# A change to a kernel

A Trainium2 kernel in Tile. Each change is traced through the code before it is run; then its result is given, and at the end why.

## The inputs

From the reference program:

~~~python
kernel_name = 'mk_xattn_seq_d2_seqx_r4_242e9b'
~~~

The reference program's inputs, by name, type and shape:

~~~text
x: float32 [2, 1024, 256]
ctx_1024: float32 [2, 64, 256]
mask_BxS2_ik0: int32 [2, 64]
L0_xattn_sa_ln_g: float32 [256]
L0_xattn_sa_ln_b: float32 [256]
L0_xattn_sa_in_w: float32 [768, 256]
L0_xattn_sa_in_b: float32 [768]
L0_xattn_sa_out_w: float32 [256, 256]
L0_xattn_sa_out_b: float32 [256]
L0_xattn_ca_q_ln_g: float32 [256]
L0_xattn_ca_q_ln_b: float32 [256]
L0_xattn_ca_kv_ln_g: float32 [256]
L0_xattn_ca_kv_ln_b: float32 [256]
L0_xattn_ca_in_w: float32 [768, 256]
L0_xattn_ca_in_b: float32 [768]
L0_xattn_ca_out_w: float32 [256, 256]
L0_xattn_ca_out_b: float32 [256]
L0_xattn_moe_ln_g: float32 [256]
L0_xattn_moe_ln_b: float32 [256]
L0_xattn_router_w: float32 [8, 256]
L0_xattn_router_b: float32 [8]
L0_xattn_e_fc1_w: float32 [8, 1024, 256]
L0_xattn_e_fc1_b: float32 [8, 1024]
L0_xattn_e_fc2_w: float32 [8, 256, 1024]
L0_xattn_e_fc2_b: float32 [8, 256]
L1_xattn_ln0_w: float32 [256]
L1_xattn_ln0_b: float32 [256]
L1_xattn_qkv_w: float32 [768, 256]
L1_xattn_sa_proj_w: float32 [256, 256]
L1_xattn_ln1_w: float32 [256]
L1_xattn_ln1_b: float32 [256]
L1_xattn_q_w: float32 [256, 256]
L1_xattn_k_w: float32 [256, 256]
L1_xattn_v_w: float32 [256, 256]
L1_xattn_ca_proj_w: float32 [256, 256]
L1_xattn_ln2_w: float32 [256]
L1_xattn_ln2_b: float32 [256]
L1_xattn_fc1_w: float32 [1024, 256]
L1_xattn_fc1_b: float32 [1024]
L1_xattn_fc2_w: float32 [256, 1024]
L1_xattn_fc2_b: float32 [256]
~~~

## The kernel

This version passes the check below. Parts that the changes do not touch are left out, as marked.

~~~python
from contextlib import ExitStack
import concourse.bass as bass
import concourse.tile as tile
from concourse import mybir
from concourse.masks import make_identity
from concourse._compat import with_exitstack
F32 = mybir.dt.float32
I32 = mybir.dt.int32
U32 = mybir.dt.uint32
AF = mybir.ActivationFunctionType
ALU = mybir.AluOpType
AX = mybir.AxisListType
PSUM = bass.MemoryType.PSUM
ENG = mybir.EngineType
P = 128
B, S, D, H, DH = 2, 1024, 256, 16, 16
SK = 64
E, DFF = 8, 1024
NT = B * S // P
TB = S // P
HP = H * 32
# ... lines 22 to 27 stand in the diff
NSLOT = 2 * B * S // 256 + E - 1
NMORE = NSLOT - E
PART = B * S
NROWS = 18 * 1024
M_TOK, M_E0, M_G0, M_G1 = range(4)
WIDE = D + 4
LNS = ["sa", "cq", "ckv", "moe", "ln0", "ln1", "ln2"]
C_LN = {n: 4 * i for i, n in enumerate(LNS)}
C_Q = [28 + 8 * i for i in range(4)]
C_K = [32 + 8 * i for i in range(4)]
# ... lines 38 to 44 left out
C_RB = 131
C_VB = 132
NCOL = 137
R_SEL = 0
NROW = 128
W_O, W_V, W_Q, W_K = 0, 512, 1024, 1536
NSELF = 2048
X_Q, NCROSS = 512, 1536
X_K, X_V, NCTX = 0, 1024, 1536
# ... lines 54 to 62 stand in the diff
    def add(self, steps, cost, **k):
        self.tasks.append(Task(steps, cost, **k))
    def advance(self, t, cell=0):
        cost = next(t.steps, None)
# ... lines 67 to 73 stand in the diff
        return cost
    def step(self, cell):
        while True:
            able = [t for t in self.tasks if t.first <= cell and self.made.issuperset(t.after)]
# ... lines 78 to 84 stand in the diff
        for t in sorted(self.tasks, key=lambda t: t.last):
            cost += max(0.0, t.left)
            most = max(most, cost / max(1, t.last - cell))
        return most
    def until(self, mark):
        for t in [t for t in self.tasks if t.mark == mark]:
            for m in t.after:
                self.until(m)
# ... lines 93 to 104 stand in the diff
    tc: tile.TileContext,
    x_in: bass.AP,
    ctx_in: bass.AP,
    mask_in: bass.AP,
# ... lines 109 to 118 left out
):
    nc = tc.nc
    const = ctx.enter_context(tc.tile_pool(name="const", bufs=1))
    wpool = ctx.enter_context(tc.tile_pool(name="wpool", bufs=1))
    small = ctx.enter_context(tc.tile_pool(name="small", bufs=2))
    psum = ctx.enter_context(tc.tile_pool(name="psum", bufs=1, space=PSUM))
    ctx.enter_context(
# ... lines 126 to 128 left out
    free = list(range(8))
    def bank():
        i = free.pop(0)
        return i, banks[:, i, :]
# ... lines 133 to 135 left out
    cols = const.tile([P, NCOL], F32, name="cols")
# ... lines 137 to 141 left out
        of, n, tag = (cross_w, NCROSS, "wc") if i % 2 else (self_w, NSELF, "ws")
# ... lines 143 to 145 left out
    nc.sync.dma_start(out=cols, in_=cols_in)
    load_x(1)
    load_attention(0)
    obs = [small.tile([P, D], F32, tag="xn", name=f"ob{i}", bufs=6) for i in range(2)]
# ... lines 150 to 155 left out
    mask_i = const.tile([1, B * SK], I32, name="mask_i")
    nc.sync.dma_start(out=mask_i, in_=mask_in)
    rw = const.tile([P, 2, E], F32, name="rw")
    nc.sync.dma_start(out=rw, in_=router_w)
    tri = const.tile([P, P], F32, name="tri")
    nc.sync.dma_start(out=tri, in_=tri_in)
    ident = const.tile([P, P], F32, name="ident")
    make_identity(nc, ident)
# ... lines 164 to 167 left out
    spread = [const.tile([P, 4, P], F32, name=f"spread{i}") for i in range(2)]
    spread_c = const.tile([P, 4, P], F32, name="spread_c")
    for t in (*spread, spread_c):
# ... lines 171 to 175 left out
    mask_f = const.tile([1, B * SK], F32, name="mask_f")
    bias_out = [const.tile([P, D], F32, name=f"bias_out{i}") for i in range(2)]
    kbd = const.tile([P, 4, B, 4 * SK], F32, name="kbd")
    vbd = const.tile([P, B, H // 2, 64], F32, name="vbd")
    nc.gpsimd.memset(kbd, 0.0)
    nc.gpsimd.memset(vbd, 0.0)
    for u in range(2):
        half = slice(SK * u, SK * (u + 1))
        nc.gpsimd.memset(
            vbd[half].rearrange("p b r c -> p (b r) c")[:, :, 32 * u + DH : 32 * u + 32], 1.0
        )
    def statistics(src, nt, tag):
        st = small.tile([P, 8, 6], F32, tag="st", name=f"st_{tag}", bufs=4)
        mv = small.tile([P, 8, 2], F32, tag="mv", name=f"mv_{tag}", bufs=6)
        rs = small.tile([P, 8], F32, tag="rs", name=f"rs_{tag}", bufs=6)
        for t in range(nt):
# ... lines 192 to 201 stand in the diff
        for t in pair:
            xn = small.tile([P, D], F32, tag="xn", name=f"xn_{tag}{t}", bufs=6)
            nc.vector.tensor_scalar(
                xn, src(t), mv[:, t, 0:1], rs[:, t : t + 1], ALU.subtract, ALU.mult
            )
            xns.append(xn)
        return xns
    def turned(xns):
        i, tp = bank()
        tp = tp.rearrange("p (k n) -> p k n", k=2)
        for n, xn in enumerate(xns):
            for k in range(2):
                nc.tensor.transpose(tp[:, k, n * P : (n + 1) * P], xn[:, k * P : (k + 1) * P], ident)
        return i, tp
    def affine(dst, i, tp, ln):
        c = C_LN[ln]
        for k in range(2):
            nc.scalar.activation(
                dst[:, k, :], tp[:, k, :], AF.Identity,
                bias=cols[:, c + 2 + k : c + 3 + k], scale=cols[:, c + k : c + k + 1],
            )
        free.append(i)
# ... lines 224 to 234 stand in the diff
            i, tp = turned(xns)
            affine(dst[:, :, t0 * P : (t0 + 2) * P], i, tp, ln)
            yield 1.0
    def add_bias(first, nt, bias):
        for t0 in range(first, first + nt, 2):
            xb = x_sb[:, t0 : t0 + 2, :]
            nc.gpsimd.tensor_tensor(xb, xb, bias.unsqueeze(1).to_broadcast([P, 2, D]), ALU.add)
    def project_task(src, w, first, t0, n):
        i, p = bank()
        p = p.rearrange("p (c d) -> p c d", d=D)
        for c in range(n):
            for k in range(2):
                nc.tensor.matmul(
                    p[:, c, :],
                    lhsT=src[:, k, (t0 + c) * P : (t0 + c + 1) * P],
# ... lines 250 to 253 left out
        xb = x_sb[:, first : first + n, :]
        nc.vector.tensor_tensor(xb, xb, p[:, :n, :], ALU.add)
        free.append(i)
        yield 2.0
    def fold_bias(i):
        w = weights[i]
        vbc = small.tile([P, 2, P], F32, tag="xn", name=f"vbc{i}", bufs=6)
        c = C_VB + 2 * i
        nc.vector.tensor_copy(vbc, cols[:, c : c + 2].unsqueeze(2).to_broadcast([P, 2, P]))
        n, pb = bank()
# ... lines 264 to 274 left out
    def compact(o, dst, sm, at):
        for j in range(4):
            nc.sync.dma_start(
                out=dst[at + DH * j : at + DH * (j + 1), :], in_=o[32 * j : 32 * j + DH, :]
# ... lines 279 to 291 left out
    def divide(dst, by):
        nc.gpsimd.tensor_tensor(dst, dst, by, ALU.mult)
    def self_attention(layer, tail, extra, when_ready):
        att = 2 * layer
        w = weights[att]
        names = f"s{layer}"
        opool = tail.enter_context(tc.tile_pool(name=f"opool{layer}", bufs=2))
        vpool = tail.enter_context(tc.tile_pool(name=f"vpool{layer}", bufs=2))
        pools = ExitStack()
        qpool = pools.enter_context(tc.tile_pool(name=f"qpool{layer}", bufs=1, side="right"))
        KS = [qpool.tile([P, S], F32, name=f"KS{layer}{i}") for i in range(NK)]
        QS = [qpool.tile([P, 512], F32, name=f"QS{layer}{i}") for i in range(4)]
        for i in range(NK):
            nc.gpsimd.tensor_copy(KS[i], cols[:, C_ONE : C_ONE + 1].to_broadcast([P, S]))
            if i < 4:
                nc.gpsimd.memset(QS[i], 0.0)
        stream, later = Stream(), {}
        def at_cell(cell, go):
            later.setdefault(cell, []).append(go)
        extra(stream, vpool, at_cell)
        ncell = 64 * B
        xT, V, ot, sums, acc = {}, {}, {}, {}, {}
        QB, mx = {}, {}
        exps = {}
        now = [-99]
        def norm(b):
            xT[b] = vpool.tile([P, 2, S], F32, tag="xT", name=f"xT_{names}{b}", bufs=1)
            yield from norm_task(
                b * TB, TB, "sa" if layer == 0 else "ln0", xT[b], f"{names}{b}"
            )
            if layer == 0:
# ... lines 323 to 325 left out
        def values(b):
            V[b] = vpool.tile([P, TB, H, VW], F32, tag="v", name=f"v_{names}{b}")
            nc.gpsimd.memset(V[b].rearrange("p c h d -> p (c h) d")[:, :, DH:], 1.0)
            for c0 in range(0, TB, 2):
                i, p = bank()
                p = p.rearrange("p (c d) -> p c d", d=D)
                for n in range(2):
                    for k in range(2):
                        nc.tensor.matmul(
                            p[:, n, :],
                            lhsT=xT[b][:, k, (c0 + n) * P : (c0 + n + 1) * P],
# ... lines 337 to 344 left out
                free.append(i)
                yield 2.0
        def project_heads(b, pair, blks, at, bias, tag):
            stage = qpool.tile(
                [P, 512 * len(blks)], F32, tag=tag, name=f"{tag}_{names}{b}{pair}{blks[0]}"
            )
            for n, blk in enumerate(blks):
                i, p = bank()
                for k in range(2):
                    nc.tensor.matmul(
                        p,
                        lhsT=w[:, at + k * D + pair * P : at + k * D + (pair + 1) * P],
                        rhs=xT[b][:, k, blk * 512 : (blk + 1) * 512],
# ... lines 358 to 360 left out
                nc.scalar.activation(
                    stage[:, 512 * n : 512 * (n + 1)], p, AF.Identity,
                    bias=cols[:, bias + pair : bias + pair + 1],
                )
                free.append(i)
                yield stage
        def spread_head(dst, stage, j, queue):
            queue.dma_start(
                out=dst[32 * (j % 4) : 32 * (j % 4) + DH, :], in_=stage[DH * j : DH * (j + 1), :]
            )
# ... lines 371 to 389 stand in the diff
            for sk in project_heads(0, 0, (0, 1), W_K, C_K[att], "stk"):
                pass
            for j in range(8):
# ... lines 393 to 395 left out
        def add_heads(h):
            if h == 0:
                stream.add(first_heads(), 5.2, mark=("Q", 0), after=[("norm", 0)])
                return
            b, qh, g = h // 8, h // 4 % 2, h % 4
            last = 8 * h - LEAD - 4
            if qh == 0:
                first = -99 if b == 0 else 8 * (4 + 4 * b + g + 1 - NK) + 10
                stream.add(
                    keys(b, g // 2), 3.6, first=first, last=last, mark=("K", h),
                    after=[("norm", b)],
                )
            stream.add(
                queries(b, qh, g // 2), 1.8, first=8 * (h - 3) if h >= 4 else -99,
                last=last, mark=("Q", h), after=[("norm", b)],
            )
        def need_heads(h):
            if h % 2 == 0:
                if h // 4 % 2 == 0 and h > 0:
                    stream.until(("K", h))
                stream.until(("Q", h))
        def largest(h):
            mxp = spread[h % 2]
            n, mt = bank()
            for i in range(4):
                nc.tensor.transpose(mt[:, i * P : (i + 1) * P], mxp[:, i, :], ident)
            QB[h] = qpool.tile([P, 512], F32, tag="qb", name=f"qb_{names}{h}", bufs=2)
            nc.vector.tensor_tensor(QB[h], QS[h % 4], mt, ALU.subtract)
            free.append(n)
            yield 0.75
        def finish(h, cell):
            b, qh, g = h // 8, h // 4 % 2, h % 4
            if g == 0:
                ot[b, qh] = opool.tile([P, 2, 512], F32, tag="ot", name=f"ot_{names}{b}{qh}")
            if g % 2 == 0:
                sums[g // 2] = small.tile([P, 32], F32, tag="sums", name=f"sums_{names}{h}")
            sm = sums[g // 2]
            dst = ot[b, qh][:, g // 2, :]
            compact(acc.pop(h), dst, sm, 64 * (g % 2))
            if g % 2 == 1:
                by = opool.tile([P, 512], F32, tag="by", name=f"by_{names}{h}", bufs=1)
                made = []
                at_cell(cell + 1, lambda: made.append(invert(sm)))
                at_cell(cell + 2, lambda: spread_out(made[0], by))
                at_cell(cell + 3, lambda: divide(dst, by))
                if g == 3:
                    at_cell(cell + 4, lambda: project(b, qh))
        def project(b, qh):
            def go():
# ... lines 445 to 451 stand in the diff
            K = KS[(4 * b + g) % NK]
            i, sc = bank()
            if kind == "a":
                qc, kh = divmod(n, 2)
                r = slice(32 * j, 32 * j + DH)
                if h not in mx:
                    mx[h] = small.tile([P, 4, 4, 2], F32, tag="mx", name=f"mx_{names}{h}", bufs=3)
# ... lines 459 to 472 left out
            def drain():
                pt = qpool.tile([P, 512], F32, tag="p1", name=f"pt_{names}{cell}{j}", bufs=12)
                nc.scalar.activation(pt, sc, AF.Exp, scale=SCALE)
                exps[cell, j] = pt
            return i, drain
        def slot(parts):
            drains = [score(*p) for p in parts]
            for i, drain in drains[::2] + drains[1::2] if len(parts) == 4 else drains:
                drain()
                free.append(i)
        def product(cell):
            h, kc = divmod(cell, 8)
            b, g = h // 8, h % 4
            if kc == 0:
                stream.until(("values", b))
            n, o = bank()
            for c in (0, 1):
                for j in range(4):
                    nc.tensor.matmul(
                        o[32 * j : 32 * j + VW, :],
                        lhsT=V[b][:, kc + c, 4 * g + j, :],
                        rhs=exps.pop((cell + c, j)),
# ... lines 495 to 504 left out
            free.append(n)
            if kc == TB - 2:
                at_cell(cell + 4, lambda: finish(h, cell + 4))
        folded = [fold_bias(i) for i in range(2)] if layer == 0 else None
        stream.add(norm(0), 4.0, mark=("norm", 0))
        stream.until(("norm", 0))
        add_heads(0)
        need_heads(0)
        stream.add(values(0), 8.0, last=0, mark=("values", 0), after=[("norm", 0)])
# ... lines 514 to 516 left out
        stream.add(norm(1), 4.0, first=30, last=64 - LEAD - 16, mark=("norm", 1))
        for h in range(8, 16, 2):
            add_heads(h)
        stream.add(
            values(1), 8.0, first=34, last=62, mark=("values", 1),
            after=[("norm", 1)] + (["filled"] if layer == 0 else []),
        )
        owed = 0.0
        for cell in range(-LEAD, ncell + 2):
            now[0] = cell
# ... lines 527 to 535 left out
            elif s or a:
                slot(s + a)
            if ahead % 8 == 7 and has_a:
                h = ahead // 8
                nc.vector.tensor_reduce(spread[h % 2][:, :, DH::32], mx.pop(h), AX.X, ALU.max)
                stream.add(largest(h), 0.75, first=cell + 1, last=cell + 2, mark=("QB", h))
            if (cell + 1) % 8 == 0 and 0 <= cell + 1 < ncell:
                stream.until(("QB", (cell + 1) // 8))
            for go in later.pop(cell, []):
                go()
            owed = min(owed, 3.0) + max(stream.pace(cell), 0.0 if has_a and has_b else 2.0)
# ... lines 547 to 550 left out
            elif cell < 0 and cell % 2 == 0:
                continue
            most = 3.0 if cell >= 0 else 4.0
            while owed > 0.6 and most > 0.0:
                cost = stream.step(cell)
                if cost is None:
                    break
                owed -= cost
                most -= cost
        pools.close()
        return stream, later
    def context_load(layer, pool):
        w = pool.tile([P, NCTX], F32, tag="cq", name=f"w_ctx{layer}")
        nc.sync.dma_start(out=w, in_=ctx_w[layer])
        c = pool.tile([P, B, D], F32, tag="cx", name=f"ctx{layer}")
# ... lines 566 to 570 left out
    def context_task(layer, w, c, pool):
        att = 2 * layer + 1
        kv = pool.tile([P, 2, B * P], F32, tag="p1", name=f"kvT{layer}", bufs=4)
# ... lines 574 to 581 stand in the diff
            affine(kv, i, tp, "ckv")
        else:
            i, tp = turned([src(t) for t in range(B)])
            nc.scalar.copy(kv, tp)
            free.append(i)
        yield 1.0
        yield 0.0
        i, pk = bank()
        pk = pk.rearrange("p (g b k) -> p g b k", g=4, b=B)
        for g in range(4):
            for k in range(2):
                nc.tensor.matmul(
                    pk[:, g],
                    lhsT=w[:, X_K + k * HP + g * P : X_K + k * HP + (g + 1) * P],
                    rhs=kv[:, k, :].rearrange("p (b c) -> p b c", b=B)[:, :, :SK],
                    start=(k == 0),
                    stop=(k == 1 and layer == 0),
                )
            if layer == 1:
                nc.tensor.matmul(
                    pk[:, g], lhsT=rows[:, R_SEL : R_SEL + P],
                    rhs=mask_f.rearrange("p (b c) -> p b c", b=B), start=False, stop=True,
# ... lines 604 to 606 left out
        for g in range(4):
            for j in range(4):
                r = slice(32 * j, 32 * j + 32)
                nc.scalar.activation(
                    kbd[r, g, :, SK * j : SK * (j + 1)], pk[r, g], AF.Identity,
                    bias=cols[r, C_K[att] + g : C_K[att] + g + 1],
                )
            yield 0.3
        free.append(i)
        i, pv = bank()
        pv = pv.rearrange("p (b d) -> p b d", b=B)
        for b in range(B):
            for k in range(2):
                nc.tensor.matmul(
                    pv[:, b, :],
                    lhsT=kv[:, k, b * P : (b + 1) * P],
# ... lines 623 to 627 left out
        for u in range(2):
            half = slice(SK * u, SK * (u + 1))
            for b in range(B):
                nc.scalar.copy(
                    vbd[half, b, :, 32 * u : 32 * u + DH],
                    pv[half, b, :].rearrange("p (r v d) -> p r v d", v=2, d=DH)[:, :, u, :],
                )
        free.append(i)
        yield 0.5
    CROSS = 30.0
    def cross_task(layer, b, qh, pool):
        att = 2 * layer + 1
        w = weights[att]
        first = b * TB + 4 * qh
        name = f"c{layer}{b}{qh}"
        xT = pool.tile([P, 2, 512], F32, tag="cx", name=f"xT_{name}")
# ... lines 644 to 650 stand in the diff
            for k in range(2):
                nc.tensor.matmul(
                    p,
                    lhsT=w[:, X_Q + k * HP + g * P : X_Q + k * HP + (g + 1) * P],
                    rhs=xT[:, k, :],
                    start=(k == 0),
                    stop=(k == 1),
                )
            nc.scalar.activation(
                q[:, g, :], p, AF.Identity, bias=cols[:, C_Q[att] + g : C_Q[att] + g + 1]
            )
            free.append(i)
            yield 1.72
        mxp = spread_c
        for gp in range(2):
            for t in range(4):
                i, p = bank()
                p = p.rearrange("p (g n) -> p g n", g=2)
                for n in range(2):
                    g = 2 * gp + n
# ... lines 671 to 677 left out
                nc.vector.tensor_reduce(
                    mxp[:, t, :].rearrange("p (j r) -> p r j", r=32)[
# ... lines 680 to 682 left out
                    AX.X,
                    ALU.max,
                )
# ... lines 686 to 692 stand in the diff
        mts = pool.tile([P, 512], F32, tag="osb", name=f"mts_{name}", bufs=2)
        nc.scalar.copy(mts, mt)
        free.append(i)
# ... lines 696 to 702 stand in the diff
        ]
        def scores(g):
            pts = []
            got = [bank() for _ in range(2)]
            for r in range(2):
                half = slice(64 * r, 64 * (r + 1))
# ... lines 709 to 715 left out
            for r in range(2):
                pt = pool.tile([P, 512], F32, tag="p1", name=f"pt_{name}{g}{r}", bufs=4)
                nc.scalar.activation(pt, got[r][1], AF.Exp, scale=SCALE)
                free.append(got[r][0])
                pts.append(pt)
            return pts
        def product(g, pts):
            i, o = bank()
# ... lines 724 to 731 left out
            osb = pool.tile([P, 512], F32, tag="osb", name=f"osb_{name}{g}", bufs=2)
            nc.scalar.copy(osb, o)
            free.append(i)
            return lambda: compact(osb, ot[:, g // 2, :], sums[g // 2], 64 * (g % 2))
        todo, made, by = [], {}, {}
        def turn(n, step):
            if step == 0:
                made[n] = invert(sums[n])
            elif step == 1:
                by[n] = pool.tile([P, 512], F32, tag="by", name=f"by_{name}{n}")
                spread_out(made[n], by[n])
            else:
                divide(ot[:, n, :], by[n])
        held = None
        for g in range(5):
            if g < 4:
                pts = scores(g)
            if todo:
                todo.pop(0)()
            if held is not None:
                todo.append(product(*held))
            held = (g, pts)
# ... lines 754 to 770 stand in the diff
    results = tc.dram_tile([2 * B * S + NROWS, D], F32, name="results")
    def apart(group, ins):
        tc.declare_no_dep(ins.ins, group=group, reason="distinct rows")
        tc.add_to_no_dep_group(group, ins.ins)
    def fill(t, n):
        half = t[:, 4 * (n % 2) : 4 * (n % 2) + 4, :]
        if n < 2:
            nc.gpsimd.memset(half[:, :, :], 0.0)
            nc.gpsimd.memset(half[:, :, D + M_E0], -1.0)
            nc.gpsimd.tensor_scalar(
                half[:, :, D + M_TOK], cols[:, C_FILL : C_FILL + 4], 512.0 * n, None, ALU.add
# ... lines 782 to 788 left out
            in_=half.rearrange("p n c -> p (n c)"),
        )
    def dispatch_task(unit, pool):
# ... lines 792 to 835 stand in the diff
        hots = [pool.tile([P, 4, E], F32, tag=f"hot{k}", name=f"hot{k}_{name}") for k in range(2)]
        for k in range(2):
            hot = hots[k]
            nc.vector.tensor_reduce(mx[:, k, :], lg, AX.X, ALU.max)
            nc.vector.tensor_tensor(hot, lg, mx[:, k, :].unsqueeze(2).to_broadcast(shape), ALU.is_equal)
            nc.vector.tensor_tensor(hot, hot, desc_b, ALU.mult)
# ... lines 842 to 848 stand in the diff
                    xd[:, :, D + M_E0], first, -1.0, float(E), ALU.mult, ALU.add
                )
        h0, h1 = [h.rearrange("p t e -> p e t") for h in hots]
        chosen = small.tile([P, E, 4], F32, tag="chosen", name=f"chosen_{name}")
        upto = small.tile([P, E, 4], F32, tag="upto", name=f"upto_{name}")
        before = small.tile([P, E, 4], F32, tag="before", name=f"before_{name}")
# ... lines 855 to 865 left out
            nc.vector.tensor_copy(inside, upto[:, :, 3])
        else:
            nc.vector.tensor_tensor(
# ... lines 869 to 875 stand in the diff
        nc.tensor.matmul(
            pk, lhsT=ones, rhs=before.rearrange("p e t -> p (e t)"), start=False, stop=True
        )
        ga = small.tile([P, 2, 4], F32, tag="ga", name=f"ga_{name}")
        nc.vector.tensor_tensor(ga[:, 1, :], mx[:, 1, :], mx[:, 0, :], ALU.subtract)
        nc.scalar.activation(ga[:, 1, :], ga[:, 1, :], AF.Exp)
        place = small.tile([P, E, 4], F32, tag="place", name=f"place_{name}")
        nc.vector.tensor_tensor(
            place,
            pk.rearrange("p (e t) -> p e t", e=E),
            cols[:, C_BASE : C_BASE + E].unsqueeze(2).to_broadcast([P, E, 4]),
            ALU.add,
        )
        free.append(i)
        nc.vector.tensor_scalar(ga[:, 0, :], ga[:, 1, :], 1.0, None, ALU.add)
        nc.vector.reciprocal(ga[:, 0, :], ga[:, 0, :])
        nc.vector.tensor_copy(xd[:, :, D + M_G0], ga[:, 0, :])
# ... lines 893 to 899 stand in the diff
            nc.vector.tensor_tensor(mine, hots[k], place.rearrange("p e t -> p t e"), ALU.mult)
# ... lines 901 to 907 stand in the diff
                    "sorted",
                    nc.gpsimd.indirect_dma_start(
                        out=sorted_rows[:, :],
# ... lines 911 to 916 left out
    def slots():
        i, pn = bank()
        nc.tensor.matmul(pn[:, :E], lhsT=ones, rhs=inside, start=True, stop=True)
# ... lines 920 to 926 stand in the diff
            cols[:, C_TILE : C_TILE + E].unsqueeze(1).to_broadcast([P, E, E]),
            ALU.is_gt,
        )
        nt = small.tile([P, E], F32, tag="ntl", name="ntl")
# ... lines 931 to 937 stand in the diff
            over, number.unsqueeze(2).to_broadcast(shape), upto.unsqueeze(1).to_broadcast(shape), ALU.is_ge
        )
        who = const.tile([P, NMORE], F32, name="who")
        nc.vector.tensor_reduce(who, over, AX.X, ALU.add)
        si = const.tile([P, 2, NMORE], I32, name="si")
        row = const.tile([P, NMORE], F32, name="row")
        nc.vector.tensor_scalar(row, who, float(E - 1), None, ALU.min)
        nc.vector.tensor_copy(si[:, 0, :], row)
        nc.vector.tensor_tensor(over, over, nt.unsqueeze(1).to_broadcast(shape), ALU.mult)
        nc.vector.tensor_reduce(row, over, AX.X, ALU.add)
# ... lines 948 to 956 left out
    def mixture(slotw, early):
        load_attention(2)
        pools = ExitStack()
        epool = pools.enter_context(tc.tile_pool(name="epool", bufs=2))
        rows_of, w_of = {}, dict(enumerate(early))
        si = who = None
        def number(i, s, low, top):
            return nc.values_load(
# ... lines 965 to 968 left out
                skip_runtime_bounds_check_because="made from counts that add up to 4096",
# ... lines 970 to 973 left out
        def load_rows(s):
            xs = epool.tile([P, 2, WIDE], F32, tag="xs", name=f"xs_{s}", bufs=3)
# ... lines 976 to 980 left out
        def turn(s):
            xs = rows_of.pop(s)
            i, tp = bank()
            tp = tp.rearrange("p (k n) -> p k n", k=2)
            for k in range(2):
                for h in range(2):
                    nc.tensor.transpose(
                        tp[:, k, h * P : (h + 1) * P], xs[:, h, k * P : (k + 1) * P], ident
                    )
            xT = epool.tile([P, 2, 256], F32, tag="xsT", name=f"xsT_{s}")
            affine(xT, i, tp, "moe")
            other = small.tile([P, 2], F32, tag="other", name=f"other_{s}")
# ... lines 993 to 996 left out
            to = small.tile([P, 2], U32, tag="to", name=f"to_{s}", bufs=4)
            tof = small.tile([P, 2], F32, tag="tof", name=f"tof_{s}")
            nc.vector.scalar_tensor_tensor(
                tof, other, float(B * S), xs[:, :, D + M_TOK], ALU.mult, ALU.add
            )
            nc.vector.tensor_copy(to, tof)
            gate = small.tile([P, 2], F32, tag="gate", name=f"gate_{s}", bufs=4)
# ... lines 1004 to 1006 left out
            return xT, to, gate
        def first(s, xT, between):
            w = w_of[s]
            h1 = epool.tile([P, 8, 256], F32, tag="h1", name=f"h1_s{s}")
            for f0 in range(0, 8, 2):
                i, ph = bank()
# ... lines 1013 to 1061 left out
        held = None
        for s in range(NSLOT):
            xT, to, gate = turned
            nxt = {}
            def between():
                if s + 1 < NSLOT:
                    nxt["t"] = turn(s + 1)
            h1 = first(s, xT, between)
            if s == 0:
                si, who = slots()
            if held is not None:
                second(*held)
# ... lines 1074 to 1077 left out
            held = (s, h1, to, gate)
            turned = nxt.get("t")
        second(*held)
        ys = []
        for blk in range(4):
            for k in range(2):
                y = epool.tile([P, 4, D], F32, tag="y", name=f"y_{blk}{k}", bufs=8)
                r = k * B * S + blk * 512
# ... lines 1086 to 1088 left out
                ys.append(y)
        for blk in range(4):
            xb = x_sb[:, 4 * blk : 4 * blk + 4, :]
            for k in range(2):
                nc.vector.tensor_tensor(xb, xb, ys[2 * blk + k], ALU.add)
        pools.close()
    def forward_norm(blk, hT, w2):
        yield from norm_task(4 * blk, 4, "ln2", hT, f"f{blk}")
        add_bias(4 * blk, 4, w2[:, W_B2 - W_2 : W_B2 - W_2 + D])
    def forward_task(blk, hT, w1, w2, pool):
        name = f"f{blk}"
        h1 = pool.tile([P, 8, 512], F32, tag="fh", name=f"h1_{name}")
        for f in range(8):
            i, ph = bank()
            for k in range(2):
                at = W_1 + k * DFF + f * P
                nc.tensor.matmul(
                    ph, lhsT=w1[:, at : at + P], rhs=hT[:, k, :], start=(k == 0), stop=(k == 1)
                )
            at = W_B1 - W_2 + f
            nc.scalar.activation(h1[:, f, :], ph, AF.Gelu, bias=w2[:, at : at + 1])
            free.append(i)
            yield 1.72
        for t0 in range(0, 4, 2):
            i, py = bank()
            py = py.rearrange("p (h d) -> p h d", d=D)
            for n in range(2):
                t = t0 + n
                for f in range(8):
                    nc.tensor.matmul(
                        py[:, n, :],
                        lhsT=h1[:, f, t * P : (t + 1) * P],
                        rhs=w2[:, f * D : (f + 1) * D],
# ... lines 1122 to 1126 left out
            at = 4 * blk + t0
            nc.vector.tensor_tensor(x_sb[:, at : at + 2, :], x_sb[:, at : at + 2, :], py, ALU.add)
            free.append(i)
            nc.sync.dma_start(out=out_view[:, at : at + 2, :], in_=x_sb[:, at : at + 2, :])
            yield 2.0
    def prepare(folded):
        nc.vector.tensor_copy(mask_f, mask_i)
        nc.vector.tensor_scalar(mask_f, mask_f, -1.0, 40000.0, ALU.add, ALU.mult)
        nc.vector.tensor_scalar(desc, cols[:, C_IOTA : C_IOTA + E], -1.0, float(E), ALU.mult, ALU.add)
# ... lines 1136 to 1141 stand in the diff
        w, c = context_load(layer, cpool)
        made = []
        def extra(stream, vpool, at_cell):
            if layer == 0:
# ... lines 1146 to 1148 left out
                    at_cell(n - 6, lambda n=n: fill(t, n))
                at_cell(nfill - 6, lambda: stream.made.add("filled"))
            else:
                at_cell(104, lambda: made.extend(forward_weights(vpool)))
# ... lines 1153 to 1166 stand in the diff
    def forward_weights(pool):
        w1 = pool.tile([P, W_2], F32, tag="xT", name="w_ff1", bufs=1)
        nc.sync.dma_start(out=w1, in_=ff_w[E, :, :W_2])
# ... lines 1170 to 1190 stand in the diff
    with ExitStack() as tail:
        stream, later, made = block(1, tail)
        w1, w2 = made
        fpool = tail.enter_context(tc.tile_pool(name="fpool", bufs=1, side="right"))
# ... lines 1195 to 1207 stand in the diff
    l0 = {k[len("L0_xattn_") :]: v for k, v in a.items() if k.startswith("L0_xattn_")}
    l1 = {k[len("L1_xattn_") :]: v for k, v in a.items() if k.startswith("L1_xattn_")}
    f32 = np.float32
    def heads_out(w):
# ... lines 1212 to 1251 left out
    cols = np.zeros((P, NCOL), f32)
    lns = {
        "sa": (l0["sa_ln_g"], l0["sa_ln_b"]),
        "cq": (l0["ca_q_ln_g"], l0["ca_q_ln_b"]),
        "ckv": (l0["ca_kv_ln_g"], l0["ca_kv_ln_b"]),
        "moe": (l0["moe_ln_g"], l0["moe_ln_b"]),
        "ln0": (l1["ln0_w"], l1["ln0_b"]),
        "ln1": (l1["ln1_w"], l1["ln1_b"]),
        "ln2": (l1["ln2_w"], l1["ln2_b"]),
    }
    for n, (g, b) in lns.items():
        cols[:, C_LN[n] : C_LN[n] + 2] = g.reshape(2, P).T
        cols[:, C_LN[n] + 2 : C_LN[n] + 4] = b.reshape(2, P).T
    def head_columns(bias, places):
        t = np.zeros((4, 4, 32), f32)
        if bias is not None:
            t[..., :DH] = bias.reshape(4, 4, DH)
# ... lines 1269 to 1274 left out
    cols[:, C_Q[0] : C_Q[0] + 2] = s_b[0].reshape(2, P).T
    cols[:, C_K[0] : C_K[0] + 2] = s_b[1].reshape(2, P).T
    for i, q, k in ((1, c_b[0], c_b[1]), (3, None, None)):
        cols[:, C_Q[i] : C_Q[i] + 4] = head_columns(q, lambda g: [DH + 4] if i == 3 else [])
        cols[:, C_K[i] : C_K[i] + 4] = head_columns(k, lambda g: [DH + g])
    cols[:, C_ONE] = np.arange(P) % 32 == DH
    cols[:, C_VB : C_VB + 2] = s_b[2].reshape(2, P).T
    cols[:, C_VB + 2 : C_VB + 4] = c_b[2].reshape(2, P).T
    cols[:, C_IOTA : C_IOTA + E] = np.arange(E, dtype=f32)
    cols[:, C_BASE : C_BASE + E] = PART * np.arange(E, dtype=f32)
    cols[:, C_TOK : C_TOK + NT] = P * np.arange(NT)[None, :] + np.arange(P)[:, None]
    cols[:, C_FILL : C_FILL + 4] = B * S + 4 * np.arange(P)[:, None] + np.arange(4)[None, :]
# ... lines 1287 to 1328 left out
~~~

## The check

Each version is built for the chip and then run in the instruction-level simulator with its race detector on. The run must end, and the outputs must be finite and agree with the reference within bounds. A version can fail by a data race, a semaphore race, a deadlock, NaN or inf, wrong values, a read of memory that it has not written, or a refusal by the build. The simulator fills memory that was never written with NaN and refuses most reads of bytes that still belong to an earlier tile. Tile gives a tile its slot at its first write; tiles of one tag take their slots in the order in which the code first writes them, while other ready work may be reordered; a deadlock over slots is found when the kernel is built.

## Change 1, to the kernel above

~~~diff
--- before.py
+++ after.py
@@ -22,6 +22,8 @@
 SCALE = 0.25
 EPS = 1e-5
 LEAD = 10
+CELL = 2.9
+DUE = [[100, 150, 190, 999], [68, 102, 136, 999]]
 VW = 20
 NK = 5
 NPAIR = 2 * 2 * B * 2 * 2
@@ -54,9 +56,9 @@
 W_1, W_2, W_B2, W_B1 = 0, 2048, 4096, 4352
 NFF = 4360
 class Task:
-    def __init__(self, steps, cost, first=-99, last=9999, mark=None, after=()):
+    def __init__(self, steps, cost, first=-99, last=9999, mark=None, after=(), rank=0):
         self.steps, self.left, self.first, self.last = steps, cost, first, last
-        self.mark, self.after = mark, after
+        self.mark, self.after, self.rank = mark, after, rank
 class Stream:
     def __init__(self):
         self.tasks, self.made = [], set()
@@ -67,7 +69,7 @@
         if cost is None:
             self.tasks.remove(t)
             self.made.add(t.mark)
-        elif cost == 0.0:
+        elif cost <= 0.0:
             t.first = max(t.first, cell + 1)
         else:
             t.left -= cost
@@ -78,7 +80,7 @@
             if not able:
                 return None
             cost = self.advance(min(able, key=lambda t: t.last), cell)
-            if cost:
+            if cost and cost > 0.0:
                 return cost
     def pace(self, cell):
         most, cost = 0.0, 0.0
@@ -93,12 +95,24 @@
             while t in self.tasks:
                 self.advance(t)
         assert mark in self.made, mark
-    def finish(self):
-        while self.tasks:
-            able = [t for t in self.tasks if self.made.issuperset(t.after)]
-            assert able
-            for t in able:
-                self.advance(t)
+    def rest(self, later, cell, mark=None):
+        now, ready = 0.0, {}
+        while (self.tasks or later) and mark not in self.made:
+            for c in sorted(later):
+                if (c - cell) * CELL <= now:
+                    for go in later.pop(c):
+                        go()
+            tasks = [t for t in self.tasks if self.made.issuperset(t.after)]
+            able = [t for t in tasks if ready.get(t, 0.0) <= now]
+            if able:
+                t = max(able, key=lambda t: (t.rank, -t.last))
+                cost = self.advance(t)
+                if cost is not None:
+                    now += max(0.0, cost)
+                    ready[t] = now - min(0.0, cost)
+            else:
+                now = min([ready[t] for t in tasks] + [(c - cell) * CELL for c in later])
+        return now
 @with_exitstack
 def two_blocks(
     ctx: ExitStack,
@@ -192,10 +206,11 @@
             nc.vector.bn_stats(st[:, t, :], src(t))
             nc.vector.bn_aggr(mv[:, t, :], st[:, t, :])
             if t % 2 == 1:
-                yield mv, rs
+                yield -1.2
         nc.scalar.activation(rs[:, :nt], mv[:, :nt, 1], AF.Sqrt, bias=eps)
         nc.vector.reciprocal(rs[:, :nt], rs[:, :nt])
-        yield mv, rs
+        yield -1.6
+        return mv, rs
     def center(src, pair, held, tag):
         mv, rs = held
         xns = []
@@ -224,11 +239,10 @@
     def norm_task(first, nt, ln, dst, tag):
         def src(t):
             return x_sb[:, first + t, :]
-        for held in statistics(src, nt, tag):
-            yield 0.0
+        held = yield from statistics(src, nt, tag)
         nxt = center(src, (0, 1), held, tag)
         for t0 in range(0, nt, 2):
-            yield 0.0
+            yield -1.0
             xns, nxt = nxt, None
             if t0 + 2 < nt:
                 nxt = center(src, (t0 + 2, t0 + 3), held, tag)
@@ -371,19 +385,19 @@
         def keys(b, pair):
             for stage in project_heads(b, pair, (0, 1), W_K, C_K[att], "stk"):
                 yield 1.72
-            yield 0.0
+            yield -1.0
             for j in range(8):
                 spread_head(KS[(4 * b + 2 * pair + j // 4) % NK], stage, j, nc.sync)
                 if j == 3:
-                    yield 0.0
+                    yield -2.0
         def queries(b, qh, pair):
             for stage in project_heads(b, pair, (qh,), W_Q, C_Q[att], "stq"):
                 yield 1.72
-            yield 0.0
+            yield -1.0
             for j in range(8):
                 spread_head(QS[2 * pair + j // 4], stage, j, nc.sync)
                 if j == 3:
-                    yield 0.0
+                    yield -2.0
         def first_heads():
             for sq in project_heads(0, 0, (0,), W_Q, C_Q[att], "stq"):
                 pass
@@ -445,7 +459,7 @@
                 for t0 in range(0, 4, 2):
                     yield from project_task(ot[b, qh], w, b * TB + 4 * qh + t0, t0, 2)
                 when_ready(b, qh, stream, now[0])
-            stream.add(go(), 4.0, last=now[0] + 4)
+            stream.add(go(), 4.0, last=now[0] + 4, rank=2 * b + qh)
         def score(kind, cell, j):
             h, n = divmod(cell, 8)
             b, g = h // 8, h % 4
@@ -574,8 +588,7 @@
         def src(t):
             return c[:, t, :]
         if layer == 0:
-            for held in statistics(src, B, "kv"):
-                yield 0.0
+            held = yield from statistics(src, B, "kv")
             xns = center(src, range(B), held, "kv")
             yield 0.0
             i, tp = turned(xns)
@@ -644,7 +657,7 @@
         yield from norm_task(first, 4, "cq" if layer == 0 else "ln1", xT, name)
         if layer == 0:
             add_bias(first, 4, bias_out[1])
-        yield 0.0
+        yield -1.4
         q = pool.tile([P, 4, 512], F32, tag="cq", name=f"q_{name}")
         for g in range(4):
             i, p = bank()
@@ -686,7 +699,7 @@
                 free.append(i)
                 if t % 2 == 1:
                     yield 2.0
-        yield 0.0
+        yield -1.5
         i, mt = bank()
         for t in range(4):
             nc.tensor.transpose(mt[:, t * P : (t + 1) * P], mxp[:, t, :], ident)
@@ -696,7 +709,7 @@
         for g in range(4):
             nc.gpsimd.tensor_tensor(q[:, g, :], q[:, g, :], mts, ALU.subtract)
         yield 1.0
-        yield 0.0
+        yield -2.6
         ot = pool.tile([P, 2, 512], F32, tag="cx", name=f"ot_{name}")
         sums = [
             small.tile([P, 32], F32, tag="sumc", name=f"sums_{name}{n}") for n in range(2)
@@ -754,17 +767,17 @@
             yield 2.1
         todo.pop(0)()
         turn(0, 0)
-        yield 0.0
+        yield -2.4
         turn(0, 1)
-        yield 0.0
+        yield -2.4
         turn(1, 0)
         divide(ot[:, 0, :], by[0])
-        yield 0.0
+        yield -2.4
         turn(1, 1)
-        yield 0.0
+        yield -2.6
         divide(ot[:, 1, :], by[1])
         for t0 in range(0, 4, 2):
-            yield 0.0
+            yield -1.4
             yield from project_task(ot, w, first + t0, t0, 2)
     inside = const.tile([P, E], F32, name="inside")
     sorted_rows = tc.dram_tile([NROWS, WIDE], F32, name="sorted_rows")
@@ -792,44 +805,38 @@
         name = f"m{unit}"
         def src(t):
             return x_sb[:, 4 * unit + t, :]
-        for held in statistics(src, 4, name):
-            yield 0.0
-        mv, rs = held
+        mv, rs = yield from statistics(src, 4, name)
         xd = pool.tile([P, 4, WIDE], F32, tag="dx", name=f"xd_{name}")
         for t in range(4):
             nc.vector.tensor_scalar(
                 xd[:, t, :D], src(t), mv[:, t, 0:1], rs[:, t : t + 1], ALU.subtract, ALU.mult
             )
         lg = small.tile([P, 4, E], F32, tag="lg", name=f"lg_{name}")
+        yield -1.8
+        hT = pool.tile([P, 2, 512], F32, tag="dh", name=f"hT_{name}")
         for t0 in range(0, 4, 2):
-            yield 0.0
             i, tp = turned([xd[:, t0 + n, :D] for n in range(2)])
-            hT = pool.tile([P, 2, 256], F32, tag="dh", name=f"hT_{name}{t0}")
-            affine(hT, i, tp, "moe")
-            yield 1.0
-            yield 0.0
-            i, pl = bank()
-            for k in range(2):
-                nc.tensor.matmul(
-                    pl[:E, :256], lhsT=rw[:, k, :], rhs=hT[:, k, :], start=(k == 0), stop=(k == 1)
-                )
-            lT = pool.tile([P, 256], F32, tag="dl", name=f"lT_{name}{t0}")
-            nc.scalar.activation(
-                lT[:E, :], pl[:E, :256], AF.Identity, bias=cols[:E, C_RB : C_RB + 1]
-            )
-            free.append(i)
-            yield 1.0
-            yield 0.0
-            i, pt = bank()
-            for n in range(2):
-                nc.tensor.transpose(
-                    pt[:, n * E : (n + 1) * E], lT[:E, n * P : (n + 1) * P], ident[:E, :E]
-                )
-            nc.vector.tensor_copy(
-                lg[:, t0 : t0 + 2, :].rearrange("p t e -> p (t e)"), pt[:, : 2 * E]
-            )
-            free.append(i)
-            yield 0.5
+            affine(hT[:, :, t0 * P : (t0 + 2) * P], i, tp, "moe")
+        yield 2.0
+        yield -1.8
+        i, pl = bank()
+        for k in range(2):
+            nc.tensor.matmul(
+                pl[:E, :], lhsT=rw[:, k, :], rhs=hT[:, k, :], start=(k == 0), stop=(k == 1)
+            )
+        lT = pool.tile([P, 512], F32, tag="dh", name=f"lT_{name}")
+        nc.scalar.activation(lT[:E, :], pl[:E, :], AF.Identity, bias=cols[:E, C_RB : C_RB + 1])
+        free.append(i)
+        yield 0.9
+        yield -1.0
+        i, pt = bank()
+        for n in range(4):
+            nc.tensor.transpose(
+                pt[:, n * E : (n + 1) * E], lT[:E, n * P : (n + 1) * P], ident[:E, :E]
+            )
+        nc.vector.tensor_copy(lg.rearrange("p t e -> p (t e)"), pt[:, : 4 * E])
+        free.append(i)
+        yield 0.5
         shape = [P, 4, E]
         desc_b = desc.unsqueeze(1).to_broadcast(shape)
         mx = small.tile([P, 2, 4], F32, tag="mx2", name=f"mx2_{name}")
@@ -842,7 +849,7 @@
             first = small.tile([P, 4], F32, tag="first", name=f"first_{name}{k}")
             nc.vector.tensor_reduce(first, hot, AX.X, ALU.max)
             nc.vector.tensor_tensor(hot, desc_b, first.unsqueeze(2).to_broadcast(shape), ALU.is_equal)
-            yield 0.0
+            yield -1.0
             if k == 0:
                 nc.vector.scalar_tensor_tensor(lg, hot, -3.0e38, lg, ALU.mult, ALU.add)
                 nc.vector.tensor_scalar(
@@ -869,7 +876,7 @@
                 before, before, inside.unsqueeze(2).to_broadcast([P, E, 4]), ALU.add
             )
             nc.vector.tensor_tensor(inside, inside, upto[:, :, 3], ALU.add)
-        yield 0.0
+        yield -1.2
         i, pk = bank()
         pk = pk[:, : E * 4]
         nc.tensor.matmul(pk, lhsT=tri, rhs=chosen.rearrange("p e t -> p (e t)"), start=True, stop=False)
@@ -893,7 +900,7 @@
         nc.vector.tensor_tensor(xd[:, :, D + M_G1], ga[:, 1, :], ga[:, 0, :], ALU.mult)
         nc.vector.tensor_copy(xd[:, :, D + M_TOK], cols[:, C_TOK + 4 * unit : C_TOK + 4 * unit + 4])
         yield 0.6
-        yield 0.0
+        yield -1.5
         at = small.tile([P, 2, 4], U32, tag="at", name=f"at_{name}")
         for k in range(2):
             mine = small.tile([P, 4, E], F32, tag="mine", name=f"mine_{name}{k}")
@@ -901,7 +908,7 @@
             atf = small.tile([P, 4], F32, tag="atf", name=f"atf_{name}{k}")
             nc.vector.tensor_reduce(atf, mine, AX.X, ALU.add)
             nc.vector.tensor_copy(at[:, k, :], atf)
-            yield 0.0
+            yield -0.5
         for t in range(4):
             for k in range(2):
                 apart(
@@ -920,7 +927,7 @@
         count = small.tile([P, E], F32, tag="count", name="count")
         nc.vector.tensor_copy(count, pn[:, :E])
         free.append(i)
-        has = small.tile([P, E, E], F32, tag="has", name="has")
+        has = small.tile([P, E, E], F32, tag="xn", name="has", bufs=6)
         nc.vector.tensor_tensor(
             has,
             count.unsqueeze(2).to_broadcast([P, E, E]),
@@ -931,7 +938,7 @@
         nc.vector.tensor_reduce(nt, has, AX.X, ALU.add)
         upto = small.tile([P, E], F32, tag="ntu", name="ntu")
         nc.vector.tensor_tensor_scan(upto, ones[:, :E], nt, 0.0, ALU.mult, ALU.add)
-        over = small.tile([P, NMORE, E], F32, tag="over", name="over", bufs=1)
+        over = small.tile([P, NMORE, E], F32, tag="xn", name="over", bufs=6)
         shape = [P, NMORE, E]
         number = cols[:, C_SLOT : C_SLOT + NMORE]
         nc.vector.tensor_tensor(
@@ -1136,6 +1143,7 @@
         for i, (n, pb) in enumerate(folded):
             nc.vector.tensor_copy(bias_out[i], pb)
             free.append(n)
+    lastpool = ExitStack()
     def block(layer, tail):
         cpool = tail.enter_context(tc.tile_pool(name=f"cpool{layer}", bufs=1))
         dpool = tail.enter_context(tc.tile_pool(name=f"dpool{layer}", bufs=1))
@@ -1153,14 +1161,21 @@
             stream.add(context_task(layer, w, c, cpool), 9.0, last=30, mark="context")
         def when_ready(b, qh, stream, cell):
             n = 2 * b + qh
+            pool, after = cpool, ["context"]
+            if layer == 0 and n == 3:
+                pool = lastpool.enter_context(
+                    tc.tile_pool(name="lastpool", bufs=1, side="right")
+                )
+            elif n > 0:
+                after = [("cross", n - 1)]
             stream.add(
-                cross_task(layer, b, qh, cpool), CROSS, first=cell + 1, last=cell + 34,
-                mark=("cross", n), after=[("cross", n - 1) if n > 0 else "context"],
+                cross_task(layer, b, qh, pool), CROSS, first=cell + 1, last=DUE[layer][n],
+                mark=("cross", n), after=after, rank=n,
             )
             if layer == 0:
                 stream.add(
-                    dispatch_task(n, dpool), 7.0, last=cell + 40, mark=("dispatch", n),
-                    after=[("cross", n), "filled"],
+                    dispatch_task(n, dpool), 7.0, last=DUE[layer][n] + 6, mark=("dispatch", n),
+                    after=[("cross", n), "filled"] + ([("dispatch", n - 1)] if n else []), rank=n,
                 )
         stream, later = self_attention(layer, tail, extra, when_ready)
         return stream, later, made
@@ -1170,21 +1185,14 @@
         w2 = pool.tile([P, NFF - W_2], F32, tag="v", name="w_ff2")
         nc.sync.dma_start(out=w2, in_=ff_w[E, :, W_2:])
         return w1, w2
-    def rest(stream, later):
-        cell = 64 * B + 2
-        while later:
-            for go in later.pop(cell, []):
-                go()
-            for n in range(2):
-                stream.step(cell)
-            cell += 1
-        stream.finish()
     with ExitStack() as outer:
         tail = ExitStack()
         stream, later, _ = block(0, tail)
+        stream.rest(later, 64 * B + 2, ("cross", 3))
+        lastpool.close()
         slotw = outer.enter_context(tc.tile_pool(name="slotw", bufs=3, side="right"))
         early = [expert_weights(slotw, s, s) for s in range(2)]
-        rest(stream, later)
+        stream.rest(later, 64 * B + 2)
         tail.close()
         mixture(slotw, early)
     load_attention(3)
@@ -1195,13 +1203,14 @@
         for blk in range(4):
             hT = fpool.tile([P, 2, 512], F32, tag="fx", name=f"hT_f{blk}", bufs=4)
             stream.add(
-                forward_norm(blk, hT, w2), 3.0, mark=("ready", blk), after=[("cross", blk)]
+                forward_norm(blk, hT, w2), 3.0, mark=("ready", blk), after=[("cross", blk)],
+                rank=blk,
             )
             stream.add(
                 forward_task(blk, hT, w1, w2, fpool), 28.0, mark=("forward", blk),
-                after=[("ready", blk)] + ([("forward", blk - 1)] if blk else []),
-            )
-        rest(stream, later)
+                after=[("ready", blk)] + ([("forward", blk - 1)] if blk else []), rank=blk,
+            )
+        stream.rest(later, 64 * B + 2)
 def _layout(inputs):
     import numpy as np
     a = {k: np.asarray(v) for k, v in inputs.items()}
~~~

### Trace

1. The hunks, in the diff's order.
 - Constants `CELL = 2.9` and `DUE`, host-side only.
 - `Task` gets `rank`; no buffer.
 - `advance`: `cost <= 0.0` now defers a task. `step` returns only positive costs.
 - `finish` becomes `rest(later, cell, mark=None)`, which decides which generators are run to the end after the cell loop.
 - `statistics` yields negative gaps and returns `mv, rs`; tags `st`, `mv`, `rs`.
 - `norm_task`, `keys`, `queries`, `context_task`, `cross_task`: gap values.
 - `project`'s `go()` task gets a rank.
 - `dispatch_task`: `hT` becomes [P,2,512], `lT` becomes [P,512], both tag `dh`; tag `dl` goes; the router matmul is 512 wide.
 - `slots`: `has` and `over` move to tag `xn`, bufs 6.
 - `block`: cross 3 of layer 0 uses `lastpool` on the right side; `after`, `last` and `rank` change.
 - The drivers: `rest` with `("cross", 3)`, then `lastpool.close()`, then `rest` without a mark; in layer 1, `rest` without a mark.

2. `statistics`, nt = 4: t = 1 and t = 3 yield -1.2, then Sqrt and reciprocal, then `yield -1.6`, then `return mv, rs`. `held = yield from statistics(...)` receives the pair and `center` unpacks `mv, rs = held`. With nt = 2 for kv there is one -1.2 and then the -1.6. Nothing reads `rs` before the reciprocal. Closed.

3. Router in `dispatch_task`. Can `hT` and `lT` share one slot, given `dpool` with bufs=1? `hT` is 2·512·4 = 4096 B and `lT` is 2048 B, so the slot is 4096 B, against 2048 + 1024 B before. `lT`'s first write is the activation from `pl`, which follows both matmuls that read `hT`, and those are `hT`'s last readers. The next unit's `hT` waits on the transposes of `lT`, whose successors need no later `dh` tile. Units are now chained by `("dispatch", n - 1)`. No cycle.

4. Shapes there: `pl[:E, :]` is 8 × 512 fp32 = 2 KiB, one whole bank; the Trainium skill's PSUM page allows 512 fp32 per matmul output. The four transposes write `pt[:, 8n : 8n+8]`, and the copy reads 32 columns, in the order of `lg`'s (t e). Only `lT[:E]` is written and only `lT[:E]` is read. Closed.

5. `has` is 64 floats and `over` is NMORE·E = 15·8 = 120 floats; a slot of `xn` has 256. Two of the six slots are taken, with the tag's own bufs value. Fits.

6. `lastpool`. Can it open while `qpool` is still on the right side? For h = 15 `product` reaches kc = 6 at cell 126 and registers `finish` at 130. The loop ends at `ncell + 1` = 129, so the entry stays in `later`. `pools.close()` comes before `rest` pops it, so `project(1, 1)` and `when_ready(1, 1)` run with `qpool` gone. `slotw` opens after `lastpool.close()`. The printed tags, cx 4 KiB, cq 8, p1 8, osb 4, by 2 at bufs 1, come to 26 KiB, against `KS` alone at 20 KiB plus `QS` at 8 in the closed pool. Closed.

7. Shared state between cross 2 and cross 3 now that they may interleave: `mxp = spread_c`. Cross 3 may overwrite maxima that cross 2 has not transposed yet. The values only become `mts`, one shift per query and head, which is subtracted from `q` before Exp and cancels in the division by the sums. Layer 0 adds no mask (`if layer == 1:` guards it). So the mixture of maxima changes the result only if another block's maximum is tens of units off; a minor risk. The tag `sumc` has two slots for up to four live tiles; whether the order of first writes can close a cycle depends on `invert`, whose lines are left out.

8. `rest`, first call, `mark = ("cross", 3)`, cell 130. `later` holds 130. At now = 0 `finish(15)` runs; it registers 131 to 134, due at 2.9, 5.8, 8.7 and 11.6. At 11.6 `project(1, 1)` adds `go()`, which yields twice 2.0, and its third resume runs `when_ready`, which adds cross 3 and dispatch 3. An empty `able` advances `now` to the least of `ready` and `later`, and every task not able has a `ready` entry. The loop ends when `("cross", 3)` enters `made`.

9. What remains then? Dispatch 3 has `after=[("cross", n), "filled"] + [("dispatch", n - 1)]`. It becomes runnable only when `("cross", 3)` is in `made`, which is exactly when the loop stops. So not one step of dispatch 3 has run, and it is left for `stream.rest(later, 64 * B + 2)`.

10. That second call has `mark=None`. The loop is `while (self.tasks or later) and mark not in self.made`. Is None ever in `made`? `advance` does `self.made.add(t.mark)` for every exhausted task, without a test. `stream.add(go(), 4.0, last=now[0] + 4, rank=2 * b + qh)` passes no mark, and `Task` defaults to `mark=None`. The resume of `go()` that calls `when_ready` is the one that exhausts it, so None entered `made` before any cross task of that query block could start. Cross 3 finished in step 8, so None is certainly present. The condition is false on the first test and `rest` returns `now` = 0.0 with nothing traced.

11. Consequence in layer 0: `tail.close()` and `mixture` follow. Unit 3's tokens 1536 to 2047 are never scattered into `sorted_rows`. Their rows in `results`, at k·2048 + 1536 onwards, get no expert output: `to` is `other·B*S + xs[M_TOK]`, and rows that no dispatch overwrote carry token numbers from 2048 upwards through `C_FILL`, with M_E0 = -1. At the end `mixture` loads all four blocks (`r = k * B * S + blk * 512`) and adds them with `nc.vector.tensor_tensor(xb, xb, ys[2 * blk + k], ALU.add)`. For blk = 3 no printed line writes the k = 0 half. The computation of `other` is left out, so the k = 1 half is not claimed.

12. Layer 1 gives a second consequence that needs no hidden line. A new `Stream` runs there, and its first `go()`, for h = 3, becomes due near cell 38, so None enters `made` during the cell loop. Even if it did not, `rest` would quit at the first exhausted `go()`. The forward tasks are added after `block(1, tail)` returns and are driven only by `stream.rest(later, 64 * B + 2)`, which stops at once. `nc.sync.dma_start(out=out_view[:, at : at + 2, :], ...)` stands only in `forward_task`, so the output gets no write on that path. The removed `finish` looped on `while self.tasks` and did not meet this.

13. Does the omission make a build error or a hang? Unfinished generators have issued complete instructions, and work that was never traced waits on nothing. `assert mark in self.made` belongs to `until`, not to `rest`. Nothing printed refuses an output without a store.

14. Weighing. The empty `rest` calls are certain on every schedule and lie above the possible `sumc` ordering trouble and the harmless sharing of `spread_c`. Memory that was never written holds NaN in the simulator: the unit-3 rows of `results` hold it, and the output itself is left unwritten. These are DRAM bytes that belong to no earlier tile, so NaN on the way or in the output is the expected form; a report as an unwritten read is the nearest alternative. The forecast is a failure with NaN.

Verdict before the run: it produces NaN or inf (chance of passing: 4 in 100).

### Result

The version deadlocked.

~~~text
DeadlockException: Deadlock detected!
Tile sums_c0111_4880 (needed by I-4931, InstDMACopy from kernel.py::294) is waiting for a slot of tag 'sumc' of pool 'small' (bufs=2); all of that tag's slots are held by sums_c0100_4835, sums_c0110_4879.
Tile osb_c0103_4965 (needed by I-4966, InstTensorCopy from kernel.py::746) is waiting for a slot of tag 'osb' of pool 'cpool0' (bufs=2); all of that tag's slots are held by osb_c0101_4876, osb_c0102_4956.
If the tiles on a line above must be live at the same time, raise bufs= for their tag or give some of them another tag.
  line 1334, in kernel: with _tile.TileContext(nc) as tc:
~~~

## Trying a fix

Layer 0's cross 3 no longer waits for cross 2, because its `after` stays `["context"]`, so both are traced interleaved. Their four `sumc` tiles share two slots, held by `sums_c0100` and `sums_c0110`; `sums_c0111` waits. Cross 2 still needs `sums_c0100` until `turn(0, 0)`, traced after `osb_c0103`. That tile waits for `osb_c0101` and `osb_c0102`; the compact of `osb_c0102` first writes `sums_c0101`, which comes behind `sums_c0111` in the tag's order. The ring closes. Each task needs two slots, so `bufs=4` supplies both and keeps the overlap; `osb` is per pool and only follows. Step 10 found a further printed fault: `rest` without a mark stops on the None that `go()` leaves in `made`. It is mended in the loop's condition, covering both calls.

~~~diff
--- before.py
+++ after.py
@@ -98,5 +98,5 @@
     def rest(self, later, cell, mark=None):
         now, ready = 0.0, {}
-        while (self.tasks or later) and mark not in self.made:
+        while (self.tasks or later) and (mark is None or mark not in self.made):
             for c in sorted(later):
                 if (c - cell) * CELL <= now:
@@ -713,5 +713,6 @@
         ot = pool.tile([P, 2, 512], F32, tag="cx", name=f"ot_{name}")
         sums = [
-            small.tile([P, 32], F32, tag="sumc", name=f"sums_{name}{n}") for n in range(2)
+            small.tile([P, 32], F32, tag="sumc", name=f"sums_{name}{n}", bufs=4)
+            for n in range(2)
         ]
         def scores(g):
~~~

At most one cross task in `cpool` and one in `lastpool` hold sums, so four slots suffice in program order. The cost is 2 × 128 = 256 B per partition, while `has` and `over` already left their own slots. The mended `rest` now traces dispatch 3 and all forward tasks. Remaining risks are six `xn` slots if four norms overlap in layer 1, the shared `spread_c`, and the left-out `invert`. A pass is likelier than not. Chance of passing: 77 in 100.

The patched version passed the check.

The run confirms both mends together; neither was run alone, and the patched version was not run on a chip. The patch cures the fault: two slots for each of two overlapping tasks, with no order added and the overlap kept, for 256 B per partition. "The ring closes" is partly inferred and accounts for `sums_c0100` only. It does not say why `osb_c0101` or `sums_c0110` kept its slot. `spread_c` is still shared by both tasks, as step 7 noted, and was left alone.

## Why change 1 failed

The deciding rule is that of a fixed order: on an engine whose instructions keep the written order, as `tc.manual_schedule` (in lines left out) makes SP do here, an instruction that needs a slot which only a later instruction on that engine frees deadlocks the build. Before the change every cross task after the first waited on `("cross", n - 1)`, so one task's pair of sums filled the tag's two slots and was done before the next pair. The second holder is cross 3's own first tile, whose `invert` is also traced after the waiting write; the lines of `invert` are left out.

The second fault has its own rule: a default that means "no mark" must not be looked up in a set into which unmarked tasks put the same None.

On a chip. The build stops while the instructions are being ordered, so no program exists and nothing reaches a chip.

The trace in hindsight. Step 7 stood at the right place: it counted two `sumc` slots for up to four live tiles, then left the cycle to `invert`. The order of first writes needs none of those hidden lines. The printed loop gives it: `todo.pop(0)()` at g = 4 runs the `compact` of g = 2, the first write of `sums[1]`, before `turn(0, 0)`, and `rank` lets cross 3 reach it first. Whether that order closes a ring still rests on left-out lines, as step 7 said. Step 14 went wrong in ranking the trouble below the empty `rest` calls, which the build never reached as a run.

Steps 9, 10 and 12 hold as code reading, but the NaN forecast from them was never run, because the build stopped first. The patched version mends that condition as well. Step 13 looked for a hang only from the omitted work.

To carry over. When a change lets two generator tasks that were chained overlap, count the slots of every tag they both use and list the first writes in the order that the new priority rule produces, up to the write that needs a slot held by the slower task.
